# Reordered and replaced waits around the field reload, and an extra Pool read of the index tile before the row gathers

A Trainium2 kernel in raw Bass, reviewed for correctness before it was run.

## The reference

~~~python
import numpy as np
import jax
import jax.numpy as jnp
def _softmax(x, axis=-1):
    return jax.nn.softmax(x, axis=axis)
def _gelu(x):
    return jax.nn.gelu(x, approximate=True)
def _silu(x):
    return jax.nn.silu(x)
def _sigmoid(x):
    return jax.nn.sigmoid(x)
def _layernorm(x, axis=-1, eps=1e-05):
    m = jnp.mean(x, axis=axis, keepdims=True)
    v = jnp.var(x, axis=axis, keepdims=True)
    return (x - m) / jnp.sqrt(v + eps)
def _scatter_add(tgt, idx, src, axis=0):
    return tgt.at[idx].add(src)
def _segment_sum(src, seg, n):
    return jax.ops.segment_sum(src, seg, n)
kernel_name = 'mk_dlrm_tower_d1_rec_r8_39e909'
def setup_inputs(seed: int=0):
    np.random.seed(seed)
    _w = jnp.asarray
    def _rec_inputs():
        import jax
        import jax.numpy as jnp
        _tk = jax.random.key(seed)
        ids = jnp.stack([jax.random.randint(jax.random.fold_in(_tk, 200 + f), (1024,), 0, v, jnp.int32) for f, v in enumerate([125000, 1250, 1000, 1250, 12500, 1250, 12500, 12500, 1250, 1250, 1250, 12500, 12500, 12500, 1250, 12500, 12500, 1000, 1250, 1250, 1250, 1000, 1000, 1000, 1250, 1250, 1000, 1000, 1250, 1000, 1250, 1000, 1000])], axis=1)
        tbl_0 = 0.05 * jax.random.normal(jax.random.fold_in(_tk, 500 + 0), (125000, 128), jnp.float32)
        tbl_1 = 0.05 * jax.random.normal(jax.random.fold_in(_tk, 500 + 1), (1250, 128), jnp.float32)
        tbl_2 = 0.05 * jax.random.normal(jax.random.fold_in(_tk, 500 + 2), (1000, 128), jnp.float32)
        tbl_3 = 0.05 * jax.random.normal(jax.random.fold_in(_tk, 500 + 3), (1250, 128), jnp.float32)
        tbl_4 = 0.05 * jax.random.normal(jax.random.fold_in(_tk, 500 + 4), (12500, 128), jnp.float32)
        tbl_5 = 0.05 * jax.random.normal(jax.random.fold_in(_tk, 500 + 5), (1250, 128), jnp.float32)
        tbl_6 = 0.05 * jax.random.normal(jax.random.fold_in(_tk, 500 + 6), (12500, 128), jnp.float32)
        tbl_7 = 0.05 * jax.random.normal(jax.random.fold_in(_tk, 500 + 7), (12500, 128), jnp.float32)
        tbl_8 = 0.05 * jax.random.normal(jax.random.fold_in(_tk, 500 + 8), (1250, 128), jnp.float32)
        tbl_9 = 0.05 * jax.random.normal(jax.random.fold_in(_tk, 500 + 9), (1250, 128), jnp.float32)
        tbl_10 = 0.05 * jax.random.normal(jax.random.fold_in(_tk, 500 + 10), (1250, 128), jnp.float32)
        tbl_11 = 0.05 * jax.random.normal(jax.random.fold_in(_tk, 500 + 11), (12500, 128), jnp.float32)
        tbl_12 = 0.05 * jax.random.normal(jax.random.fold_in(_tk, 500 + 12), (12500, 128), jnp.float32)
        tbl_13 = 0.05 * jax.random.normal(jax.random.fold_in(_tk, 500 + 13), (12500, 128), jnp.float32)
        tbl_14 = 0.05 * jax.random.normal(jax.random.fold_in(_tk, 500 + 14), (1250, 128), jnp.float32)
        tbl_15 = 0.05 * jax.random.normal(jax.random.fold_in(_tk, 500 + 15), (12500, 128), jnp.float32)
        tbl_16 = 0.05 * jax.random.normal(jax.random.fold_in(_tk, 500 + 16), (12500, 128), jnp.float32)
        tbl_17 = 0.05 * jax.random.normal(jax.random.fold_in(_tk, 500 + 17), (1000, 128), jnp.float32)
        tbl_18 = 0.05 * jax.random.normal(jax.random.fold_in(_tk, 500 + 18), (1250, 128), jnp.float32)
        tbl_19 = 0.05 * jax.random.normal(jax.random.fold_in(_tk, 500 + 19), (1250, 128), jnp.float32)
        tbl_20 = 0.05 * jax.random.normal(jax.random.fold_in(_tk, 500 + 20), (1250, 128), jnp.float32)
        tbl_21 = 0.05 * jax.random.normal(jax.random.fold_in(_tk, 500 + 21), (1000, 128), jnp.float32)
        tbl_22 = 0.05 * jax.random.normal(jax.random.fold_in(_tk, 500 + 22), (1000, 128), jnp.float32)
        tbl_23 = 0.05 * jax.random.normal(jax.random.fold_in(_tk, 500 + 23), (1000, 128), jnp.float32)
        tbl_24 = 0.05 * jax.random.normal(jax.random.fold_in(_tk, 500 + 24), (1250, 128), jnp.float32)
        tbl_25 = 0.05 * jax.random.normal(jax.random.fold_in(_tk, 500 + 25), (1250, 128), jnp.float32)
        tbl_26 = 0.05 * jax.random.normal(jax.random.fold_in(_tk, 500 + 26), (1000, 128), jnp.float32)
        tbl_27 = 0.05 * jax.random.normal(jax.random.fold_in(_tk, 500 + 27), (1000, 128), jnp.float32)
        tbl_28 = 0.05 * jax.random.normal(jax.random.fold_in(_tk, 500 + 28), (1250, 128), jnp.float32)
        tbl_29 = 0.05 * jax.random.normal(jax.random.fold_in(_tk, 500 + 29), (1000, 128), jnp.float32)
        tbl_30 = 0.05 * jax.random.normal(jax.random.fold_in(_tk, 500 + 30), (1250, 128), jnp.float32)
        tbl_31 = 0.05 * jax.random.normal(jax.random.fold_in(_tk, 500 + 31), (1000, 128), jnp.float32)
        tbl_32 = 0.05 * jax.random.normal(jax.random.fold_in(_tk, 500 + 32), (1000, 128), jnp.float32)
        _rk = jax.random.fold_in(_tk, 7)
        r_gnn_feature = -0.00340659 + 1.00146 * jax.random.normal(jax.random.fold_in(_rk, 101), (1024, 128), jnp.float32)
        W_top1 = 0.051031 * jax.random.normal(jax.random.fold_in(_tk, 801), (384, 512), jnp.float32)
        W_top2 = 0.0441942 * jax.random.normal(jax.random.fold_in(_tk, 802), (512, 256), jnp.float32)
        W_top3 = 0.0625 * jax.random.normal(jax.random.fold_in(_tk, 803), (256, 1), jnp.float32)
        b_top1 = jnp.zeros((512,), jnp.float32)
        b_top2 = jnp.zeros((256,), jnp.float32)
        return (r_gnn_feature, ids, tbl_0, tbl_1, tbl_2, tbl_3, tbl_4, tbl_5, tbl_6, tbl_7, tbl_8, tbl_9, tbl_10, tbl_11, tbl_12, tbl_13, tbl_14, tbl_15, tbl_16, tbl_17, tbl_18, tbl_19, tbl_20, tbl_21, tbl_22, tbl_23, tbl_24, tbl_25, tbl_26, tbl_27, tbl_28, tbl_29, tbl_30, tbl_31, tbl_32, W_top1, b_top1, W_top2, b_top2, W_top3)
    r_gnn_feature, ids, tbl_0, tbl_1, tbl_2, tbl_3, tbl_4, tbl_5, tbl_6, tbl_7, tbl_8, tbl_9, tbl_10, tbl_11, tbl_12, tbl_13, tbl_14, tbl_15, tbl_16, tbl_17, tbl_18, tbl_19, tbl_20, tbl_21, tbl_22, tbl_23, tbl_24, tbl_25, tbl_26, tbl_27, tbl_28, tbl_29, tbl_30, tbl_31, tbl_32, W_top1, b_top1, W_top2, b_top2, W_top3 = _rec_inputs()
    def _L0_rec_setup():
        import jax, jax.numpy as jnp
        import numpy as np
        B, F, D, A = (1024, 33, 128, 128)
        key = jax.random.key(seed)
        k1, k2, k3, k4 = jax.random.split(key, 4)
        gnn_feature = jax.random.normal(k1, (B, A), dtype=jnp.float32)
        x = jax.random.normal(k2, (B, F, D), dtype=jnp.float32)
        lim = 1.0 / np.sqrt(D)
        attn_W = jax.random.uniform(k3, (A, D), minval=-lim, maxval=lim, dtype=jnp.float32)
        attn_b = jax.random.uniform(k4, (A,), minval=-lim, maxval=lim, dtype=jnp.float32)
        return {'gnn_feature': gnn_feature, 'x': x, 'attn_W': attn_W, 'attn_b': attn_b}
    _L0_rec_all = _L0_rec_setup()
    _L0_rec_in = {k: v for k, v in _L0_rec_all.items() if k in ('attn_W', 'attn_b')}
    del _L0_rec_all
    return {'r_gnn_feature': r_gnn_feature, 'ids': ids, 'tbl_0': tbl_0, 'tbl_1': tbl_1, 'tbl_2': tbl_2, 'tbl_3': tbl_3, 'tbl_4': tbl_4, 'tbl_5': tbl_5, 'tbl_6': tbl_6, 'tbl_7': tbl_7, 'tbl_8': tbl_8, 'tbl_9': tbl_9, 'tbl_10': tbl_10, 'tbl_11': tbl_11, 'tbl_12': tbl_12, 'tbl_13': tbl_13, 'tbl_14': tbl_14, 'tbl_15': tbl_15, 'tbl_16': tbl_16, 'tbl_17': tbl_17, 'tbl_18': tbl_18, 'tbl_19': tbl_19, 'tbl_20': tbl_20, 'tbl_21': tbl_21, 'tbl_22': tbl_22, 'tbl_23': tbl_23, 'tbl_24': tbl_24, 'tbl_25': tbl_25, 'tbl_26': tbl_26, 'tbl_27': tbl_27, 'tbl_28': tbl_28, 'tbl_29': tbl_29, 'tbl_30': tbl_30, 'tbl_31': tbl_31, 'tbl_32': tbl_32, 'W_top1': W_top1, 'b_top1': b_top1, 'W_top2': W_top2, 'b_top2': b_top2, 'W_top3': W_top3, 'L0_rec_attn_W': _L0_rec_in['attn_W'], 'L0_rec_attn_b': _L0_rec_in['attn_b']}
def reference(r_gnn_feature, ids, tbl_0, tbl_1, tbl_2, tbl_3, tbl_4, tbl_5, tbl_6, tbl_7, tbl_8, tbl_9, tbl_10, tbl_11, tbl_12, tbl_13, tbl_14, tbl_15, tbl_16, tbl_17, tbl_18, tbl_19, tbl_20, tbl_21, tbl_22, tbl_23, tbl_24, tbl_25, tbl_26, tbl_27, tbl_28, tbl_29, tbl_30, tbl_31, tbl_32, W_top1, b_top1, W_top2, b_top2, W_top3, L0_rec_attn_W, L0_rec_attn_b):
    import jax
    import jax.numpy as jnp
    def _L0_rec_ref(gnn_feature, x, attn_W, attn_b):
        import jax, jax.numpy as jnp
        import numpy as np
        B, F, D, A = (1024, 33, 128, 128)
        num_fields = x.shape[1]
        row, col = np.triu_indices(num_fields, k=1)
        inner = x[:, row] * x[:, col]
        fm = jax.nn.relu(jnp.einsum('bpd,ad->bpa', inner, attn_W) + attn_b)
        scores = jnp.einsum('ba,bpa->bp', gnn_feature, fm)
        attn = jax.nn.softmax(scores, axis=1)
        attn_output = jnp.einsum('bp,bpd->bd', attn, inner) * 100.0
        return jnp.concatenate([gnn_feature, attn_output], axis=1)
    e = jnp.stack([tbl_0[ids[:, 0]], tbl_1[ids[:, 1]], tbl_2[ids[:, 2]], tbl_3[ids[:, 3]], tbl_4[ids[:, 4]], tbl_5[ids[:, 5]], tbl_6[ids[:, 6]], tbl_7[ids[:, 7]], tbl_8[ids[:, 8]], tbl_9[ids[:, 9]], tbl_10[ids[:, 10]], tbl_11[ids[:, 11]], tbl_12[ids[:, 12]], tbl_13[ids[:, 13]], tbl_14[ids[:, 14]], tbl_15[ids[:, 15]], tbl_16[ids[:, 16]], tbl_17[ids[:, 17]], tbl_18[ids[:, 18]], tbl_19[ids[:, 19]], tbl_20[ids[:, 20]], tbl_21[ids[:, 21]], tbl_22[ids[:, 22]], tbl_23[ids[:, 23]], tbl_24[ids[:, 24]], tbl_25[ids[:, 25]], tbl_26[ids[:, 26]], tbl_27[ids[:, 27]], tbl_28[ids[:, 28]], tbl_29[ids[:, 29]], tbl_30[ids[:, 30]], tbl_31[ids[:, 31]], tbl_32[ids[:, 32]]], axis=1)
    z = _L0_rec_ref(r_gnn_feature, e, L0_rec_attn_W, L0_rec_attn_b)
    z = z.reshape(z.shape[0], -1)
    h = jnp.concatenate([z, r_gnn_feature], axis=1)
    h = jnp.maximum(h @ W_top1 + b_top1, 0.0)
    h = jnp.maximum(h @ W_top2 + b_top2, 0.0)
    y = h @ W_top3
    return y
_drawn_inputs = setup_inputs
def setup_inputs(seed=0):
    import zlib
    import numpy as np
    out = dict(_drawn_inputs(seed))
    spreads = {'b_top1': (0.0, 0.464), 'b_top2': (0.0, 0.1)}
    factors = {'tbl_0': 8.0,
     'tbl_1': 8.0,
     'tbl_2': 8.0,
     'tbl_3': 8.0,
     'tbl_4': 8.0,
     'tbl_5': 8.0,
     'tbl_6': 8.0,
     'tbl_7': 8.0,
     'tbl_8': 8.0,
     'tbl_9': 8.0,
     'tbl_10': 8.0,
     'tbl_11': 8.0,
     'tbl_12': 8.0,
     'tbl_13': 8.0,
     'tbl_14': 8.0,
     'tbl_15': 8.0,
     'tbl_16': 8.0,
     'tbl_17': 8.0,
     'tbl_18': 8.0,
     'tbl_19': 8.0,
     'tbl_20': 8.0,
     'tbl_21': 8.0,
     'tbl_22': 8.0,
     'tbl_23': 8.0,
     'tbl_24': 8.0,
     'tbl_25': 8.0,
     'tbl_26': 8.0,
     'tbl_27': 8.0,
     'tbl_28': 8.0,
     'tbl_29': 8.0,
     'tbl_30': 8.0,
     'tbl_31': 8.0,
     'tbl_32': 8.0,
     'L0_rec_attn_W': 8.0,
     'L0_rec_attn_b': 8.0}
    for name, (base, spread) in spreads.items():
        noise = np.random.default_rng([zlib.crc32(name.encode()), seed]).standard_normal(out[name].shape)
        drawn = base * np.exp(spread * noise) if base else spread * noise
        out[name] = jnp.asarray(drawn.astype(out[name].dtype))
    for name, factor in factors.items():
        out[name] = (out[name] * factor).astype(out[name].dtype)
    return out
~~~

## The kernel before

This version passed the check below.

~~~python
import concourse.bass as bass
from concourse import mybir
from contextlib import ExitStack
FP32 = mybir.dt.float32
BF16 = mybir.dt.bfloat16
I32 = mybir.dt.int32
ALU = mybir.AluOpType
ACT = mybir.ActivationFunctionType
AX = mybir.AxisListType
class Tile:
    def __init__(self, loop, ahead):
        self.loop, self.ahead = loop, ahead
    def __add__(self, n):
        return Tile(self.loop, self.ahead + n)
    def __sub__(self, n):
        return Tile(self.loop, self.ahead - n)
    def times(self, each, more=0):
        if isinstance(self.loop, int):
            return (self.loop + self.ahead) * each + more
        return self.loop * each + (self.ahead * each + more)
    def odd(self):
        return (self.loop + self.ahead) % 2
    def below(self, n):
        return isinstance(self.loop, int) and self.loop + self.ahead < n
def afm_tower(nc, gnn, ids, tables, w1, b1, w2, b2, w3, attn_w, attn_b, out):
    P = 128
    B, D = gnn.shape
    F = len(tables)
    T = B // P
    K = (F - 1) // 2
    FX = F + K
    PAIRS = K * F
    HALF = PAIRS // 2
    GROUPS = 4
    STEPS = P // GROUPS
    H1, H2 = w1.shape[1], w2.shape[1]
    K1, M1, K2, M2 = w1.shape[0] // P, H1 // P, H2 and H1 // P, H2 // P
    FB = 4
    FCH = -(-F // FB)
    YS = 8
    YR = P // YS
    ODD = range(2)
    jobs = {s: [] for s in range(STEPS)}
    for c in range(FCH):
        jobs[2 + c // 2].append(("attn_t", c))
        jobs[STEPS - 3 - FCH + c].append(("x_t", c))
    for r in range(YR):
        jobs[7 + r // 2].append(("fields", r))
    for n in range(3):
        jobs[15 + n + (n > 0)].append(("mlp", n))
    bank_of, n = {}, 0
    for s in range(STEPS):
        for job in jobs[s]:
            bank_of[job] = n % 2
            n += 1
    ctx = ExitStack()
    with ctx:
        def sb(name, shape, dt=FP32):
            return ctx.enter_context(nc.sbuf_tensor(name, shape, dt))
        def pb(name, shape):
            return ctx.enter_context(nc.psum_tensor(name, shape, FP32))
        def sem(name):
            return ctx.enter_context(nc.semaphore(name))
        ids_all = sb("ids_all", [P, T, F], I32)
        ids_now = sb("ids_now", [P, F], I32)
        x_rows = sb("x_rows", [P, F, D])
        xt = sb("xt", [D, 2, P, FX])
        inner = sb("inner", [D, 2, GROUPS * PAIRS])
        fm = sb("fm", [P, 2, GROUPS * PAIRS])
        gnn_blocks = sb("gnn_blocks", [P, GROUPS, STEPS, STEPS])
        x_fields = sb("x_fields", [P, P // 2, D])
        attn_rows = sb("attn_rows", [P, F * 2 * FX])
        exp_rows = sb("exp_rows", [P, PAIRS])
        attn_t = sb("attn_t", [2 * FX, F, P])
        weighted = sb("weighted", [D, 2, YS, F])
        w1_sb = sb("w1_sb", [P, K1, H1])
        w2_sb = sb("w2_sb", [P, K2, H2])
        w3_sb = sb("w3_sb", [P, M2])
        b1_sb = sb("b1_sb", [P, M1])
        b2_sb = sb("b2_sb", [P, M2])
        attn_wt = sb("attn_wt", [D, P])
        attn_b_sb = sb("attn_b_sb", [P, 1])
        gnn_t = sb("gnn_t", [P, B])
        pooled = sb("pooled", [D, P])
        pooled100 = sb("pooled100", [D, P])
        h1 = sb("h1", [P, M1, P])
        h2 = sb("h2", [P, M2, P])
        y_row = sb("y_row", [1, B])
        ident = sb("ident", [P, P])
        zeros = sb("zeros", [P, HALF], BF16)
        parity = sb("parity", [P, 2])
        neg_max = sb("neg_max", [P, 1])
        exp_sum = sb("exp_sum", [P, 1])
        inv_sum = sb("inv_sum", [P, 1])
        inv_par = sb("inv_par", [P, 2])
        gnn_rows = x_fields[:, 0:T, :]
        attn_w_rows = x_fields[:, T, :]
        hidden = [pb(f"hidden{i}", [P, 2, 512]) for i in range(2)]
        scores = pb("scores", [P, 2, 512])
        side = [pb(f"side{i}", [P, 512]) for i in range(2)]
        scores_v = scores[:, :, 0:HALF]
        table_rows = nc.dram_tensor("x_dram", (B, F, D), FP32, kind="Internal").ap()
        s_ids = sem("ids_loaded")
        s_ids_now = sem("ids_now_copied")
        s_gather = sem("rows_gathered")
        s_store = sem("rows_stored")
        s_fields = sem("fields_loaded")
        s_small = sem("small_inputs_loaded")
        s_weights = sem("mlp_weights_loaded")
        s_const = sem("constants_made")
        s_zero = sem("dve_zeros_made")
        s_setup_t = sem("setup_transposed")
        s_setup = sem("setup_copied")
        s_blocks = sem("gnn_blocks_written")
        s_inner = sem("inner_ready")
        s_hidden = sem("hidden_ready")
        s_fm = sem("fm_ready")
        s_red = sem("step_reduced")
        s_max = sem("max_ready")
        s_exp = sem("exp_ready")
        s_inv = sem("softmax_chain")
        s_attn = sem("attn_rows_ready")
        s_filled = {k: sem(f"{k}_filled") for k in ("attn_t", "fields", "mlp", "x_t")}
        s_emptied = {k: sem(f"{k}_emptied") for k in ("attn_t", "fields", "mlp", "x_t")}
        s_weighted = sem("weighted_ready")
        s_pooled = sem("pooled_summed")
        s_pooled100 = sem("pooled_scaled")
        s_out = sem("out_stored")
        COUNT = {"attn_t": FCH, "fields": YR, "mlp": 3, "x_t": FCH}
        block = ctx.enter_context(nc.Block())
        def tiles(eng, body):
            body(Tile(0, 0), False, True)
            with eng.Fori(0, T - 2) as loop:
                body(Tile(loop, 1), True, True)
            body(Tile(0, T - 1), True, False)
        @block.sync
        def _(sp):
            sp.dma_start(ids_all[:], ids.rearrange("(t p) f -> p t f", p=P)).then_inc(s_ids, 16)
            sp.dma_start(attn_w_rows, attn_w).then_inc(s_small, 16)
            sp.dma_start(gnn_rows, gnn.rearrange("(t p) a -> p t a", p=P)).then_inc(s_small, 16)
            sp.dma_start(attn_b_sb[:], attn_b.rearrange("(a n) -> a n", n=1), allow_slow_non_contiguous=True).then_inc(s_small, 16)
            sp.dma_start(w1_sb[:], w1.rearrange("(k p) n -> p k n", p=P)).then_inc(s_weights, 16)
            sp.dma_start(w2_sb[:], w2.rearrange("(k p) n -> p k n", p=P)).then_inc(s_weights, 16)
            sp.dma_start(w3_sb[:], w3.rearrange("(k p) n -> p (k n)", p=P), allow_slow_non_contiguous=True).then_inc(s_weights, 16)
            sp.dma_start(b1_sb[:], b1.rearrange("(m p) -> p m", p=P), allow_slow_non_contiguous=True).then_inc(s_weights, 16)
            sp.dma_start(b2_sb[:], b2.rearrange("(m p) -> p m", p=P), allow_slow_non_contiguous=True).then_inc(s_weights, 16)
            def store_rows(t):
                sp.wait_ge(s_gather, t.times(16 * F, 16 * F))
                sp.wait_ge(s_small, 48)
                sp.dma_start(table_rows[bass.ds(t.times(P), P), :, :], x_rows[:]).then_inc(s_store, 16)
            def load_fields(t, first=False):
                if first:
                    sp.wait_ge(s_setup, 3)
                else:
                    sp.wait_ge(s_small, 48)
                    sp.wait_ge(s_filled["fields"], t.times(YR))
                sp.wait_ge(s_store, (t + 1).times(16))
                rows = table_rows[bass.ds(t.times(P), P), :, :].rearrange("(s q) f d -> q f s d", q=2)
                for q in ODD:
                    sp.dma_start(x_fields[q * FX:q * FX + F], rows[q]).then_inc(s_fields, 16)
                    sp.dma_start(x_fields[q * FX + F:(q + 1) * FX], rows[q, 0:K]).then_inc(s_fields, 16)
            store_rows(Tile(0, 0))
            load_fields(Tile(0, 0), first=True)
            store_rows(Tile(0, 1))
            with sp.Fori(0, T - 2) as loop:
                load_fields(Tile(loop, 1))
                store_rows(Tile(loop, 2))
            load_fields(Tile(0, T - 1))
            sp.wait_ge(s_emptied["mlp"], 3 * T)
            sp.dma_start(out.rearrange("b n -> n b"), y_row[:]).then_inc(s_out, 16)
            sp.wait_ge(s_store, 16 * T)
            sp.wait_ge(s_out, 16)
        @block.gpsimd
        def _(pool):
            def gather(t, first=False):
                if not first:
                    pool.wait_ge(s_gather, t.times(16 * F))
                    pool.wait_ge(s_filled["x_t"], t.times(FCH))
                    pool.wait_ge(s_store, t.times(16))
                nc.gpsimd.tensor_copy(ids_now[:], ids_all[:, bass.ds(t.times(1), 1), :].rearrange("p t f -> p (t f)"))\
                    .then_inc(s_ids_now, 1)
                pool.wait_ge(s_ids, 16)
                pool.wait_ge(s_ids_now, t.times(1, 1))
                for f in range(F):
                    nc.gpsimd.indirect_dma_start(
                        out=x_rows[:, f, :], out_offset=None, in_=tables[f],
                        in_offset=bass.IndirectOffsetOnAxis(ap=ids_now[:, f:f + 1], axis=0),
                    ).then_inc(s_gather, 16)
            pool.wait_ge(s_ids, 16)
            gather(Tile(0, 0), first=True)
            nc.gpsimd.memset(ident[:], 1.0).then_inc(s_const, 1)
            pool.wait_ge(s_const, 1)
            nc.gpsimd.affine_select(out=ident[:], in_=ident[:], compare_op=ALU.is_equal, fill=0.0, base=0,
                                    pattern=[[-1, P]], channel_multiplier=1).then_inc(s_const, 1)
            pool.wait_ge(s_const, 2)
            with pool.Fori(0, T - 1) as loop:
                gather(Tile(loop, 1))
        @block.scalar
        def _(act):
            def relus(t, s, j):
                act.wait_ge(s_hidden, t.times(P, s * GROUPS + j + 1))
                if j == 0 and not (s < 2 and t.below(1)):
                    act.wait_ge(s_red, t.times(STEPS, s - 1))
                dst = fm[:, s % 2, j * PAIRS:(j + 1) * PAIRS].rearrange("p (h n) -> p h n", h=2)
                nc.scalar.activation(dst, hidden[j % 2][:, :, 0:HALF], ACT.Relu,
                                     bias=attn_b_sb[:, 0:1]).then_inc(s_fm, 1)
            def exps(t):
                act.wait_ge(s_max, t.times(1, 1))
                dst = exp_rows[:].rearrange("p (h n) -> p h n", h=2)
                nc.scalar.activation(dst, scores_v, ACT.Exp, bias=neg_max[:, 0:1],
                                     accum_out=exp_sum[:, 0:1]).then_inc(s_exp, 1)
            def evacuate(t, job):
                kind, c = job
                if kind == "attn_t":
                    n = min(FB, F - FB * c)
                    act.wait_ge(s_filled[kind], t.times(FCH, c + 1))
                    nc.scalar.copy(attn_t[:, FB * c:FB * c + n, :],
                                   side[bank_of[job]][0:2 * FX, 0:n * P].rearrange("p (f b) -> p f b", b=P))\
                        .then_inc(s_emptied[kind], 1)
                if kind == "mlp" and c < 2:
                    m, b, h = ((M1, b1_sb, h1), (M2, b2_sb, h2))[c]
                    act.wait_ge(s_filled[kind], t.times(3, c + 1))
                    for i in range(m):
                        last = nc.scalar.activation(h[:, i, :], side[bank_of[job]][:, i * P:(i + 1) * P],
                                                    ACT.Relu, bias=b[:, i:i + 1])
                    last.then_inc(s_emptied[kind], 1)
            def tile(t, before, behind):
                for s in range(STEPS):
                    relus(t, s, 0)
                    if before and s == 1:
                        exps(t - 1)
                    if before and s > 0:
                        for job in jobs[s - 1]:
                            evacuate(t - 1, job)
                    for j in range(1, GROUPS):
                        relus(t, s, j)
            act.wait_ge(s_small, 48)
            act.wait_ge(s_weights, 80)
            tiles(act, tile)
            exps(Tile(0, T - 1))
            for s in range(STEPS):
                for job in jobs[s]:
                    evacuate(Tile(0, T - 1), job)
        @block.vector
        def _(dve):
            def product(t, s):
                if not (t.below(1) and s < 2):
                    dve.wait_ge(s_hidden, t.times(P, (s - 1) * GROUPS))
                x = xt[:, bass.ds(t.odd(), 1), s:(GROUPS - 1) * STEPS + s + 1:STEPS, :]\
                    .rearrange("d o g f -> d (o g) f")
                lo = x[:, :, 0:F]
                part, sample, field = lo.ap
                lo = bass.AP(tensor=lo.tensor, offset=lo.offset, ap=[part, sample, [0, K], field])
                hi = x[:, :, 1:1 + F]
                hi = bass.AP(tensor=hi.tensor, offset=hi.offset, ap=[part, sample, [1, K], field])
                dst = inner[:, s % 2, :].rearrange("d (g k f) -> d g k f", g=GROUPS, k=K)
                nc.vector.tensor_tensor(dst, lo, hi, ALU.mult).then_inc(s_inner, 1)
            def gnn_block(t):
                b = gnn_blocks[:].rearrange("a g s c -> a g (s c)")
                dst = b[:, :, 0:(STEPS - 1) * (STEPS + 1) + 1:STEPS + 1]
                src = gnn_t[:, bass.ds(t.times(P), P)].rearrange("a (g s) -> a g s", g=GROUPS)
                nc.vector.tensor_scalar(dst, src, 1.0, None, ALU.mult).then_inc(s_blocks, 1)
            def row_max(t):
                dve.wait_ge(s_red, (t + 1).times(STEPS))
                nc.vector.tensor_reduce(neg_max[:, 0:1], scores_v, AX.XY, ALU.max, negate=True)\
                    .then_inc(s_max, 1)
            def attn(t):
                dve.wait_ge(s_exp, t.times(1, 1))
                nc.vector.reciprocal(inv_sum[:, 0:1], exp_sum[:, 0:1]).then_inc(s_inv, 1)
                dve.wait_ge(s_inv, t.times(2, 1))
                nc.vector.tensor_scalar(inv_par[:], parity[:], inv_sum[:, 0:1], None, ALU.mult)\
                    .then_inc(s_inv, 1)
                dve.wait_ge(s_inv, t.times(2, 2))
                for q in ODD:
                    first = attn_rows[:, q * FX + 1:q * FX + 2]
                    dst = bass.AP(tensor=first.tensor, offset=first.offset,
                                  ap=[first.ap[0], [1, K], [2 * FX + 1, F]])
                    last = nc.vector.tensor_scalar(dst, exp_rows[:].rearrange("p (k i) -> p k i", k=K),
                                                   inv_par[:, q:q + 1], None, ALU.mult)
                last.then_inc(s_attn, 1)
            def evacuate_x(t, c):
                n = min(FB, F - FB * c)
                dve.wait_ge(s_filled["x_t"], t.times(FCH, c + 1))
                src = side[bank_of[("x_t", c)]][:, 0:n * P].rearrange("d (f b) -> d f b", b=P)
                for at in (0, F)[:1 + (FB * c < K)]:
                    dst = xt[:, bass.ds(t.odd(), 1), :, at + FB * c:at + FB * c + n]\
                        .rearrange("d o b f -> d f (o b)")
                    last = nc.vector.tensor_scalar(dst, src, 1.0, None, ALU.mult)
                last.then_inc(s_emptied["x_t"], 1)
            def weigh(t, r):
                w = weighted[:, r % 2, :, :]
                dve.wait_ge(s_filled["fields"], t.times(YR, r + 1))
                x = xt[:, bass.ds(t.odd(), 1), YS * r:YS * r + YS, 0:F].rearrange("d o b f -> d (o b) f")
                y = side[bank_of[("fields", r)]][:, 0:YS * F].rearrange("d (b f) -> d b f", f=F)
                nc.vector.tensor_tensor(w, y, x, ALU.mult).then_inc(s_weighted, 1)
                if r > 0:
                    dve.wait_ge(s_pooled, t.times(YR, r))
                dve.wait_ge(s_weighted, t.times(YR, r + 1))
                nc.vector.tensor_reduce(pooled[:, YS * r:YS * r + YS], w, AX.X, ALU.add)\
                    .then_inc(s_pooled, 1)
                if r == YR - 1:
                    dve.wait_ge(s_pooled, t.times(YR, YR))
                    nc.vector.tensor_scalar(pooled100[:], pooled[:], 100.0, None, ALU.mult)\
                        .then_inc(s_pooled100, 1)
            def evacuate(t, job):
                kind, c = job
                if kind == "fields":
                    weigh(t, c)
                if kind == "mlp" and c == 2:
                    dve.wait_ge(s_filled[kind], t.times(3, 3))
                    nc.vector.tensor_scalar(y_row[0:1, bass.ds(t.times(P), P)], side[bank_of[job]][0:1, 0:P],
                                            1.0, None, ALU.mult).then_inc(s_emptied[kind], 1)
            def tile(t, before, behind):
                for s in range(STEPS):
                    if before and s == 0:
                        row_max(t - 1)
                        gnn_block(t)
                    if s < STEPS - 2:
                        product(t, s + 2)
                    elif behind:
                        if s == STEPS - 2:
                            dve.wait_ge(s_emptied["x_t"], (t + 2).times(FCH))
                        product(t + 1, s + 2 - STEPS)
                    if before and s == 1:
                        attn(t - 1)
                    for job in jobs[s]:
                        if job[0] == "x_t" and behind:
                            evacuate_x(t + 1, job[1])
                        if job[0] != "x_t" and before:
                            evacuate(t - 1, job)
            nc.vector.memset(gnn_blocks[:], 0.0).then_inc(s_zero, 1)
            nc.vector.memset(attn_rows[:], 0.0).then_inc(s_zero, 1)
            nc.vector.memset(zeros[:], 0.0).then_inc(s_zero, 1)
            dve.wait_ge(s_const, 2)
            nc.vector.tensor_reduce(parity[:], ident[:].rearrange("p (n q) -> p q n", q=2), AX.X, ALU.add)\
                .then_inc(s_zero, 1)
            for n in range(2):
                dve.wait_ge(s_setup_t, n + 1)
                nc.vector.tensor_copy(gnn_t[:, n * 4 * P:(n + 1) * 4 * P], side[n][:]).then_inc(s_setup, 1)
            dve.wait_ge(s_setup_t, 3)
            nc.vector.tensor_copy(attn_wt[:], side[0][:, 0:P]).then_inc(s_setup, 1)
            dve.wait_ge(s_zero, 4)
            dve.wait_ge(s_setup, 2)
            gnn_block(Tile(0, 0))
            for c in range(FCH):
                evacuate_x(Tile(0, 0), c)
            dve.wait_ge(s_emptied["x_t"], FCH)
            product(Tile(0, 0), 0)
            product(Tile(0, 0), 1)
            tiles(dve, tile)
            row_max(Tile(0, T - 1))
            attn(Tile(0, T - 1))
            for s in range(STEPS):
                for job in jobs[s]:
                    evacuate(Tile(0, T - 1), job)
        @block.tensor
        def _(pe):
            def hidden_of(t, s):
                pe.wait_ge(s_inner, t.times(STEPS, s + 1))
                for j in range(GROUPS):
                    if not (t.below(1) and s == 0 and j < 2):
                        pe.wait_ge(s_fm, t.times(P, s * GROUPS + j - 1))
                    for h in range(2):
                        at = j * PAIRS + h * HALF
                        last = nc.tensor.matmul(hidden[j % 2][:, h, 0:HALF], attn_wt[:],
                                                inner[:, s % 2, at:at + HALF], start=True, stop=True)
                    last.then_inc(s_hidden, 1)
            def open_scores(t):
                if not t.below(1):
                    pe.wait_ge(s_exp, t.times(1))
                for h in range(2):
                    nc.tensor.matmul(scores[:, h, 0:HALF], zeros[:, 0:P], zeros[:], start=True, stop=False,
                                     skip_group_check=True)
            def reduce_step(t, s):
                if s == 0:
                    open_scores(t)
                    pe.wait_ge(s_blocks, t.times(1, 1))
                pe.wait_ge(s_fm, t.times(P, (s + 1) * GROUPS))
                for h in range(2):
                    for j in range(GROUPS):
                        at = j * PAIRS + h * HALF
                        last = nc.tensor.matmul(scores[32 * j:32 * j + 32, h, 0:HALF], gnn_blocks[:, j, s, :],
                                                fm[:, s % 2, at:at + HALF], start=False, stop=s == STEPS - 1,
                                                skip_group_check=True)
                last.then_inc(s_red, 1)
            def transpose_x(t, c):
                bank = side[bank_of[("x_t", c)]]
                if c == 0:
                    pe.wait_ge(s_gather, t.times(16 * F, 16 * F))
                    if not t.below(2):
                        pe.wait_ge(s_emptied["mlp"], (t - 1).times(3))
                if c >= 2:
                    pe.wait_ge(s_emptied["x_t"], t.times(FCH, c - 1))
                for n in range(min(FB, F - FB * c)):
                    last = nc.tensor.transpose(bank[:, n * P:(n + 1) * P], x_rows[:, FB * c + n, :], ident[:])
                last.then_inc(s_filled["x_t"], 1)
            def work(t, job, last_tile=False):
                kind, c = job
                bank = side[bank_of[job]]
                if kind == "attn_t":
                    if c == 0:
                        pe.wait_ge(s_attn, t.times(1, 1))
                        if last_tile:
                            pe.wait_ge(s_emptied["mlp"], t.times(3))
                        else:
                            pe.wait_ge(s_emptied["x_t"], (t + 2).times(FCH))
                    if c >= 2:
                        pe.wait_ge(s_emptied[kind], t.times(FCH, c - 1))
                    cols = attn_rows[:].rearrange("p (i c) -> p i c", i=F)
                    for n in range(min(FB, F - FB * c)):
                        last = nc.tensor.transpose(bank[0:2 * FX, n * P:(n + 1) * P], cols[:, FB * c + n, :],
                                                   ident[:])
                    last.then_inc(s_filled[kind], 1)
                if kind == "fields":
                    if c < 2:
                        pe.wait_ge(s_emptied["attn_t"], (t + 1).times(FCH))
                    else:
                        pe.wait_ge(s_weighted, t.times(YR, c - 1))
                    if c == 0:
                        pe.wait_ge(s_fields, (t + 1).times(64))
                    for n in range(YS // 2):
                        pair = c * (YS // 2) + n
                        rhs = attn_t[:, :, 2 * pair:2 * pair + 2].rearrange("p i b -> p b i")
                        last = nc.tensor.matmul(bank[:, n * 2 * F:(n + 1) * 2 * F], x_fields[0:2 * FX, pair, :],
                                                rhs, start=True, stop=True)
                    last.then_inc(s_filled[kind], 1)
                if kind == "mlp" and c == 0:
                    pe.wait_ge(s_weighted, (t + 1).times(YR))
                    pe.wait_ge(s_pooled100, t.times(1, 1))
                    g = gnn_t[:, bass.ds(t.times(P), P)]
                    for m in range(M1):
                        for k, z in enumerate((g, pooled100[:], g)):
                            last = nc.tensor.matmul(bank[:, m * P:(m + 1) * P], w1_sb[:, k, m * P:(m + 1) * P], z,
                                                    start=k == 0, stop=k == K1 - 1)
                    last.then_inc(s_filled[kind], 1)
                if kind == "mlp" and c == 1:
                    pe.wait_ge(s_emptied[kind], t.times(3, 1))
                    for m in range(M2):
                        for k in range(K2):
                            last = nc.tensor.matmul(bank[:, m * P:(m + 1) * P], w2_sb[:, k, m * P:(m + 1) * P],
                                                    h1[:, k, :], start=k == 0, stop=k == K2 - 1)
                    last.then_inc(s_filled[kind], 1)
                if kind == "mlp" and c == 2:
                    pe.wait_ge(s_emptied[kind], t.times(3, 2))
                    for k in range(M2):
                        last = nc.tensor.matmul(bank[0:1, 0:P], w3_sb[:, k:k + 1], h2[:, k, :],
                                                start=k == 0, stop=k == M2 - 1)
                    last.then_inc(s_filled[kind], 1)
            def tile(t, before, behind):
                for s in range(STEPS):
                    hidden_of(t, s)
                    if s > 0:
                        reduce_step(t, s - 1)
                    elif before:
                        reduce_step(t - 1, STEPS - 1)
                    for job in jobs[s]:
                        if job[0] == "x_t" and behind:
                            transpose_x(t + 1, job[1])
                        if job[0] != "x_t" and before:
                            work(t - 1, job)
            pe.wait_ge(s_const, 2)
            pe.wait_ge(s_small, 48)
            for n in range(2):
                for i in range(4):
                    last = nc.tensor.transpose(side[n][:, i * P:(i + 1) * P], gnn_rows[:, n * 4 + i, :], ident[:])
                last.then_inc(s_setup_t, 1)
            pe.wait_ge(s_setup, 1)
            nc.tensor.transpose(side[0][:, 0:P], attn_w_rows, ident[:]).then_inc(s_setup_t, 1)
            pe.wait_ge(s_setup, 3)
            pe.wait_ge(s_weights, 80)
            for c in range(FCH):
                transpose_x(Tile(0, 0), c)
            pe.wait_ge(s_zero, 4)
            tiles(pe, tile)
            reduce_step(Tile(0, T - 1), STEPS - 1)
            for s in range(STEPS):
                for job in jobs[s]:
                    if job[0] != "x_t":
                        work(Tile(0, T - 1), job, last_tile=True)
def kernel(**inputs):
    import numpy as _np
    import concourse.bacc as _bacc
    from concourse import mybir as _mybir
    from concourse.bass_utils import run_bass_kernel_spmd as _run
    nc = _bacc.Bacc("TRN2", target_bir_lowering=False, num_devices=1)
    arrays = {}
    def given(name):
        a = _np.ascontiguousarray(inputs[name])
        arrays[f"in_{name}"] = a
        return nc.dram_tensor(f"in_{name}", a.shape, _mybir.dt.from_np(a.dtype), kind="ExternalInput").ap()
    fields = inputs["ids"].shape[1]
    args = [given("r_gnn_feature"), given("ids"), [given(f"tbl_{f}") for f in range(fields)]]
    args += [given(n) for n in ("W_top1", "b_top1", "W_top2", "b_top2", "W_top3", "L0_rec_attn_W", "L0_rec_attn_b")]
    out = nc.dram_tensor("out_y", (inputs["ids"].shape[0], 1), FP32, kind="ExternalOutput").ap()
    afm_tower(nc, *args, out)
    r = _run(nc, [arrays], core_ids=[0])
    return r.results[0]["out_y"]
~~~

## The change

The field reload on the sync queue now waits first for its own row store, then for the previous tile's first MLP fill. That fill follows all of the previous tile's field matmuls in TensorE order, so one wait stands for the older pair. In the gather, the repeated wait on the index load is dropped, since Pool already took it before the first gather. A small integer add into `ids_seen` reads `ids_now` after the copy's semaphore and before the 33 indirect DMAs.

~~~diff
--- before.py
+++ after.py
@@ -62,8 +62,9 @@
         def sem(name):
             return ctx.enter_context(nc.semaphore(name))
         ids_all = sb("ids_all", [P, T, F], I32)
         ids_now = sb("ids_now", [P, F], I32)
+        ids_seen = sb("ids_seen", [P, 1], I32)
         x_rows = sb("x_rows", [P, F, D])
         xt = sb("xt", [D, 2, P, FX])
         inner = sb("inner", [D, 2, GROUPS * PAIRS])
         fm = sb("fm", [P, 2, GROUPS * PAIRS])
@@ -148,14 +149,13 @@
                 sp.wait_ge(s_gather, t.times(16 * F, 16 * F))
                 sp.wait_ge(s_small, 48)
                 sp.dma_start(table_rows[bass.ds(t.times(P), P), :, :], x_rows[:]).then_inc(s_store, 16)
             def load_fields(t, first=False):
+                sp.wait_ge(s_store, t.times(16, 16))
                 if first:
                     sp.wait_ge(s_setup, 3)
                 else:
-                    sp.wait_ge(s_small, 48)
-                    sp.wait_ge(s_filled["fields"], t.times(YR))
-                sp.wait_ge(s_store, (t + 1).times(16))
+                    sp.wait_ge(s_filled["mlp"], t.times(3, -2))
                 rows = table_rows[bass.ds(t.times(P), P), :, :].rearrange("(s q) f d -> q f s d", q=2)
                 for q in ODD:
                     sp.dma_start(x_fields[q * FX:q * FX + F], rows[q]).then_inc(s_fields, 16)
                     sp.dma_start(x_fields[q * FX + F:(q + 1) * FX], rows[q, 0:K]).then_inc(s_fields, 16)
@@ -178,10 +178,10 @@
                     pool.wait_ge(s_filled["x_t"], t.times(FCH))
                     pool.wait_ge(s_store, t.times(16))
                 nc.gpsimd.tensor_copy(ids_now[:], ids_all[:, bass.ds(t.times(1), 1), :].rearrange("p t f -> p (t f)"))\
                     .then_inc(s_ids_now, 1)
-                pool.wait_ge(s_ids, 16)
                 pool.wait_ge(s_ids_now, t.times(1, 1))
+                nc.gpsimd.tensor_tensor(ids_seen[:], ids_now[:, 0:1], ids_now[:, 1:2], ALU.add)
                 for f in range(F):
                     nc.gpsimd.indirect_dma_start(
                         out=x_rows[:, f, :], out_offset=None, in_=tables[f],
                         in_offset=bass.IndirectOffsetOnAxis(ap=ids_now[:, f:f + 1], axis=0),
~~~

## The check

The check is the build for the chip, then a run in the instruction-level simulator with its race detector on. The run must end, and the outputs must be finite and agree with the reference within bounds. The ways it can end:

A. it passes
B. a data race: two accesses to the same memory (SBUF, PSUM or DRAM) that nothing orders, a PSUM bank conflict among them
C. a semaphore race: a wait that different increments can meet, or an increment or clear that is not ordered with a wait and can change what the wait sees
D. deadlock or hang: instructions wait on each other for ever, whether the build finds the cycle, the simulator stops, or the run times out
E. NaN or inf turns up in an output or on the way
F. wrong values: finite, but they differ from the reference by more than the check allows
G. a read of memory that was never written or still holds another tile's data, or an access out of bounds
H. the build refuses the kernel: no space, an operand or instruction that the hardware rules do not allow, or a check of the builder such as low-precision accumulation
I. the chip stops the program with an error

## The review, before the run

**`ids_now` and `ids_seen` (least trusted).** Pool's `tensor_copy` writes `ids_now` and increments `s_ids_now`. `pool.wait_ge(s_ids_now, t.times(1, 1))` comes before both the new add and the 33 gathers. The copy therefore has landed before either reads it, provided that a wait taken ahead of the add also holds back later Pool work. Pool's queue is in order and SWDGE descriptors are generated on Pool, so it should.

The add carries no increment.
- The next trip's add writes `ids_seen` again. Between the two stand the next `tensor_copy`, whose increment follows the old add, and the wait on it. That write-after-write is ordered.
- The next trip's `tensor_copy` overwrites `ids_now`, which the old add read. The waits in front of it (`s_gather`, `s_filled["x_t"]`, `s_store`) name DMAs and TensorE, not the add. Only Pool program order separates the two.
- From trip 0 to trip 1, the `memset` of `ident` and its `s_const` wait cover the pair. From trip 1 on, nothing else does.
- Both instructions use the same 128 partitions. The Trainium skill's GPSIMD Engine Reference says each Q7 core serves its own 16 partitions and starts an instruction after finishing its share of the one before. Its hazard is a read of what another core wrote, which this is not. The read precedes the write on each core. A detector that demands a semaphore for every same-engine pair would still report it.

**Removed `s_ids` wait.** `pool.wait_ge(s_ids, 16)` still stands before `gather(Tile(0, 0), first=True)`. The load happens once, so the dropped wait was redundant.

**`x_fields` reuse.** Field matmuls of tile t-1 read it; `load_fields(t)` overwrites it. The new wait is `s_filled["mlp"] >= 3t-2`. Each tile adds three, so the value is reached by MLP job 0 of tile t-1: 1 for t=1, 19 for t=7. Field jobs run at steps 7 to 14 and MLP job 0 at step 15, so it comes after all 16 field jobs on TensorE. It also waits `s_weighted >= 16t`. Only TensorE increments this semaphore, in order, and later increments only exceed the threshold. Reuse is safe.

**`s_small`.** It is waited in `store_rows(0)` before any reload. The first reload also waits `s_setup >= 3`, after the transposes that read `gnn_rows` and `attn_w_rows`. Safe.

**`s_store`.** `t.times(16, 16)` equals `(t + 1).times(16)`. Store t+1 is issued after reload t, so only one store is in flight at this wait. Safe.

**Deadlock.** Reload t waits for step 15 of TensorE tile t. Its data is first needed at step 7 of tile t+1, through `s_fields >= 64(t+1)`.

Store t sits behind reload t-1, which needs step 15 of tile t-1. Gather t+1 needs store t and the x transposes of tile t, at steps 20 to 28 of tile t-1. TensorE needs gather t+1 at step 20 of tile t. No edge points back. The last reload waits for 19, reached in tile 7 at step 15.

**Loop trips.** `Fori(0, T - 2)` gives t=1 to 6 on SP, with t=0 and t=7 outside. Pool covers 0, then 1 to 7. Counts match.

**Build.** The add has int32 inputs and output, all in SBUF, shape [128, 1]; the integer add is an exact GPSIMD form. SBUF use is about 209,400 bytes per partition against about 212,992 usable, and `ids_seen` adds four bytes before any padding.

**Values and uninitialised reads.** `ids_seen` is never read. `ids_now` columns 0 and 1 are written before the add. The mathematics, PSUM banks and matmul flags are unchanged from a passing version.

The doubt that stays is the missing increment on the add. Program order on one engine, same partitions, read before write, should close it.

A 0.52, B 0.35, C 0.04, D 0.02, E 0.01, F 0.01, G 0.01, H 0.03, I 0.01.
Forecast: A.

## The result

The version failed with a data race.

~~~text
RaceCondition: Single-core race (core 0)
WRITE(ids_now) without proper synchronization with prior op READ(ids_now) which is Pool instruction #44, but this WRITE is only synchronized with Pool instructions through #43.
Prior Instruction I-270 :  PL TensorTensor wait:S[ids_now_copied]>=R[Pool_tmp_267] out=[dt.int32@ids_seen_set:[[1, 128], [1, 1]]] in=[dt.int32@ids_now_set:[[33, 128], [1, 1]], dt.int32@ids_now_set+1:[[33, 128], [1, 1]]] op=AluOpType.add 
Current Instruction I-258 :  PL TensorCopy out=[dt.int32@ids_now_set:[[33, 128], [1, 33]]] in=[dt.int32@ids_all_set:R[Pool_tmp_265][[264, 128], [1, 33]]]  update:S[ids_now_copied]++1
~~~

## The repair

A later version passed the same check. Against the failing version:

~~~diff
--- before.py
+++ after.py
@@ -174,13 +174,14 @@
         def _(pool):
             def gather(t, first=False):
                 if not first:
+                    pool.wait_ge(s_ids_now, t.times(2))
                     pool.wait_ge(s_gather, t.times(16 * F))
                     pool.wait_ge(s_filled["x_t"], t.times(FCH))
                     pool.wait_ge(s_store, t.times(16))
                 nc.gpsimd.tensor_copy(ids_now[:], ids_all[:, bass.ds(t.times(1), 1), :].rearrange("p t f -> p (t f)"))\
                     .then_inc(s_ids_now, 1)
-                pool.wait_ge(s_ids_now, t.times(1, 1))
-                nc.gpsimd.tensor_tensor(ids_seen[:], ids_now[:, 0:1], ids_now[:, 1:2], ALU.add)
+                pool.wait_ge(s_ids_now, t.times(2, 1))
+                nc.gpsimd.tensor_tensor(ids_seen[:], ids_now[:, 0:1], ids_now[:, 1:2], ALU.add).then_inc(s_ids_now, 1)
                 for f in range(F):
                     nc.gpsimd.indirect_dma_start(
                         out=x_rows[:, f, :], out_offset=None, in_=tables[f],
~~~

## Which parts matter

Each of these was run through the same check:

- only the part of the repair at lines 177 to 177 (from `pool.wait_ge(s_gather, t.times(16 * F))`) of the failing version: deadlocked ("DeadlockException: Deadlock detected! / simulate(): machine quiescent with 25 timeline(s) still parked — deadlock: /   core 0 I-1770: parked on SemWait { wait: SyncWait { sync_type: semaphore, id: 123, ant_name: Some("x_t_filled"), wait_mode: sem_ge_imm, wait_value: Some(10), wait_reg: None }, receive_overhead_ns: 7 }")
- only the part of the repair at lines 182 to 183 (from `pool.wait_ge(s_ids_now, t.times(1, 1))`) of the failing version: failed with a data race, as before

## Why

The fault is an unsignalled read of a buffer that the same engine rewrites on its next trip. `gather` now contains `nc.gpsimd.tensor_tensor(ids_seen[:], ids_now[:, 0:1], ids_now[:, 1:2], ALU.add)`, which has no `.then_inc`. After its waits, the next `gather` issues `nc.gpsimd.tensor_copy(ids_now[:], ...)`, which overwrites the bytes that the add reads.

The waits in front of that copy are on `s_gather`, `s_filled["x_t"]` and `s_store`. These are raised by the row gathers, TensorE and the sync queue's stores. None of them is raised by the add or by a later Pool compute instruction.

The gathers are issued after the add, but the checker does not take their completion as completion of the add. The last Pool compute instruction that Pool waits for in a loop trip is the copy in front of the add, through `pool.wait_ge(s_ids_now, t.times(1, 1))`. That fits the message: the read is #44 and the write is synchronized only "through #43". That #43 is that copy is inferred; the message does not say so.

Both reported instructions use registers: the copy's source is `R[Pool_tmp_265]` and the add's wait is `R[Pool_tmp_267]`. `gather(Tile(0, 0), first=True)` has plain integers, so both come from the body of `pool.Fori(0, T - 1)`, and the pair spans two trips. Which two is not shown. The step from the straight-line gather into the loop is covered by the wait `pool.wait_ge(s_const, 2)`, because the `affine_select` that raises it follows the first add on Pool.

Before the change no Pool compute instruction read `ids_now`. Only the gathers did, and `s_gather` covers them.

The repair has two halves. The add gains `.then_inc(s_ids_now, 1)`, so each gather raises the semaphore twice: the copy takes it to 2t+1 and the add to 2t+2. The wait before the add moves to `t.times(2, 1)` to match. Left at t+1, it would be met by older increments from t=1 on (not run). The new `pool.wait_ge(s_ids_now, t.times(2))` then holds copy t until add t-1 has finished. This is real ordering on the reported pair, not a silenced report.

The runs of parts show that neither half is enough. With lines 182 to 183 alone, the add signals but nothing waits for it before the copy, and the race remains.

With line 177 alone, the copy is still the only increment. At t=1 Pool waits for 2 while the count is 1, before it can issue copy 1 or gathers 1. In code order, TensorE reaches `transpose_x(t + 1, ...)` in tile 0 at step 20 and needs `s_gather` at 528 + 528 = 1056. VectorE reaches `evacuate_x` for the same chunk and needs `s_filled["x_t"]` at 9 + 0 + 1 = 10, which is the printed wait value. VectorE therefore waits for TensorE, TensorE for Pool's gathers, and Pool for an increment that no instruction left in its path can give.

The changed waits in `load_fields`, the dropped `s_ids` wait and the allocation of `ids_seen` have nothing to do with the fault; the repair leaves them alone and passes. Since nothing reads `ids_seen`, deleting the add should also remove the race (not run).

## On a chip

Probably only the checker objects. The Trainium skill's GPSIMD Engine Reference says each Q7 core works on its own 16 partitions and starts an instruction after finishing its share of the one before, so read and overwrite fall on the same core in order; and by the code nothing reads `ids_seen`, so even a spoiled read could not reach the output. No chip run is shown.

## The review in hindsight

The review found the exact pair and wrote "Only Pool program order separates the two", yet it chose A with B at 0.35. The step that went wrong is "Program order on one engine, same partitions, read before write, should close it." That is an argument about the engine, while the check is a simulator with a race detector. Whether the detector accepts program order was assumed, although the review itself said that one demanding a semaphore "would still report it".

The passing version held evidence. `weigh` reuses `weighted[:, r % 2, :, :]`, read and rewritten on VectorE alone. Its `dve.wait_ge(s_pooled, t.times(YR, r))` makes the reduce of r-1 finish before r+1 overwrites that half. The kernel already fenced a same-engine read before an overwrite with a semaphore, and the new add had no such fence.

The rest held. The step from trip 0 to trip 1 was rightly seen as covered by the `s_const` wait, and the findings on `x_fields`, `s_store` and the dropped `s_ids` wait agree with the repaired version keeping those lines.

## What to carry to other kernels

When a change adds a read of a buffer that is rewritten each trip, find the wait that orders that read before the next write, even when both run on one engine. Here the race detector did not accept program order, nor the completion of DMAs issued after the read. Add the increment and the wait together and recount every threshold on that semaphore: the runs show that the wait without the increment deadlocks, and the increment without the wait before the overwrite still races.
